# A change to a kernel

A Trainium2 kernel in raw Bass. Each change is traced through the code before it is run; then its result is given, and at the end why.

## The inputs

The reference program's inputs, by name, type and shape:

~~~text
x: float32 [8, 256, 128]
ctx_512: float32 [8, 64, 64]
L0_xattn_Wq: float32 [128, 128]
L0_xattn_bq: float32 [128]
L0_xattn_Wk: float32 [64, 128]
L0_xattn_bk: float32 [128]
L0_xattn_Wv: float32 [64, 128]
L0_xattn_bv: float32 [128]
L0_xattn_Wo: float32 [128, 128]
L0_xattn_bo: float32 [128]
L0_ffn_Wg: float32 [8, 128, 512]
L0_ffn_Wu: float32 [8, 128, 512]
L0_ffn_Wd: float32 [8, 512, 128]
~~~

## The kernel

This version passes the check below. Parts that the changes do not touch are left out, as marked.

~~~python
from contextlib import ExitStack
import concourse.bass as bass
from concourse import mybir
from concourse.alu_op_type import AluOpType as ALU
F32 = mybir.dt.float32
BF16 = mybir.dt.bfloat16
F16 = mybir.dt.float16
I32 = mybir.dt.int32
F32R = mybir.dt.float32r
ACT = mybir.ActivationFunctionType
AX = mybir.AxisListType
P = 128
EPS = 1e-5
X_SCALE = 256.0
W_TOP = 2.0 ** 13
def build(nc, x, ctx_in, Wq, bq, Wk, bk, Wv, bv, Wo, bo, Wg, Wu, Wd, out):
    B, LQ, D = x.shape
    _, LK, DC = ctx_in.shape
    E, _, F = Wg.shape
    H = 16
    DH = D // H
    SCALE = float(DH) ** -0.5
    T = LQ // P
    NT = B * T
    R = 4
    J = H // R
    PAIRS = H // 2
    VC = 2 * DH + 2
    CB = 512 // LQ
    NC = B // CB
    CH = CB * LQ
    FT = F // P
    WE = FT * P
    KT_TILES = B * LK // P
    assert D == P and 2 * LK == P and FT == 4 and CH == 512 and NT == 16
    with ExitStack() as es:
        def sb(name, shape, dt=F32):
            return es.enter_context(nc.sbuf_tensor(name, shape, dt))
        def sem(name):
            return es.enter_context(nc.semaphore(name))
        x_sb = sb("x_sb", [P, NT, D])
        ctx_sb = sb("ctx_sb", [P, KT_TILES, DC])
        wq_sb = sb("wq_sb", [P, D])
        wk_sb = sb("wk_sb", [DC + 1, D])
        wv_sb = sb("wv_sb", [DC + 1, D])
        wo_sb = sb("wo_sb", [P, D])
        bq_sb = sb("bq_sb", [P, 1])
        bo_sb = sb("bo_sb", [P, D])
        w32 = sb("w32", [P, 3, E, WE])
        w16 = sb("w16", [P, 6, E, WE], F16)
        w_op = sb("w_op", [P, R, 3, 32])
        wk_op = sb("wk_op", [DC + 1, R, 3, 32])
        bq_op = sb("bq_op", [P, R])
        ident_op = sb("ident_op", [P, R, 3, 32])
        ident = sb("ident", [P, P])
# ... lines 56 to 61 stand in the diff
        rstd = sb("rstd", [P, NT])
        vare = sb("vare", [P, NT])
        xn = sb("xn", [P, 8, D])
# ... lines 65 to 67 left out
        xh = sb("xh", [P, NC, CH], F16)
        xl = sb("xl", [P, NC, CH], F16)
        ctxT = sb("ctxT", [DC + 1, B, 2, LK])
        q_hi = sb("q_hi", [P, B - CB, LQ], F32R)
        q_lo = sb("q_lo", [P, B - CB, LQ], F32R)
        q_all = w16[:, :, :, :].rearrange("p m e f -> p (m e f)").bitcast(F32R)[:, 0:R * (B - CB) * LQ].rearrange(
            "p (r b q) -> p r b q", r=R, b=B - CB)
        k_rows = sb("k_rows", [P, R, B, LK], F32R)
        v_res = sb("v_res", [P, B, PAIRS, DH])
        v_part = [sb(f"v_part{n}", [P, B, PAIRS, VC], BF16) for n in range(3)]
        q_op = sb("q_op", [P, 2, R, LQ], F32R)
        k_op = [sb(f"k_op{i}", [P, R, J * LK], F32R) for i in range(2)]
        nmax = [sb(f"nmax{i}", [P, 2, T, J]) for i in range(2)]
        nmax_parts = [sb(f"nmax_parts{i}", [P, 2, T, 32]) for i in range(2)]
        prob = [sb(f"prob{i}", [P, 4, LQ]) for i in range(2)]
        p_hi = [sb(f"p_hi{i}", [P, 4, LQ], F16) for i in range(2)]
        p_lo = [sb(f"p_lo{i}", [P, 4, LQ], F16) for i in range(2)]
        rsum = sb("rsum", [P, T, PAIRS, 2])
        o_sb = sb("o_sb", [P, T, H, DH])
        oT = sb("oT", [P, LQ])
        wmaxe = sb("wmaxe", [P, 3, E])
        wmax = sb("wmax", [P, 3])
        wmaxd = sb("wmaxd", [3, 4])
# ... lines 91 to 94 left out
        h32 = [prob[i // 2][:, 2 * (i % 2):2 * (i % 2) + 2, :].rearrange("p r q -> p (r q)") for i in range(4)]
        hh = [p_hi[i // 2][:, 2 * (i % 2):2 * (i % 2) + 2, :].rearrange("p r q -> p (r q)") for i in range(4)]
        hl = [p_lo[i // 2][:, 2 * (i % 2):2 * (i % 2) + 2, :].rearrange("p r q -> p (r q)") for i in range(4)]
# ... lines 98 to 103 stand in the diff
        X2_BANK = (1, 5, 5, 5)
        U = 2 * B
        s_x = [sem(f"x_loaded{c}") for c in range(NC)]
        s_bo, s_rep = sem("bo_loaded"), sem("weight_columns_repeated")
        s_wsc = sem("weights_scaled")
# ... lines 109 to 115 stand in the diff
        s_ctxT_ps, s_ctxT, s_kT_ps, s_v_ps = sem("ctxT_in_psum"), sem("ctxT_copied"), sem("kT_in_psum"), sem("v_in_psum")
        s_kh, s_kl = sem("k_hi_ready"), sem("k_lo_ready")
        s_v1, s_vr, s_v2, s_v3 = sem("v_part1"), sem("v_residue"), sem("v_part2"), sem("v_part3")
        s_bqs = sem("query_scaled")
        s_st, s_mv, s_ve, s_rstd, s_xn = sem("ln1_stats"), sem("ln1_mean_var"), sem("ln1_var_eps"), sem("ln1_rstd"), sem("ln1_rows")
        s_xnT_ps, s_xnT, s_xbo = sem("xnT_in_psum"), sem("xnT_copied"), sem("x_plus_bo")
        s_q_ps, s_qh, s_ql = sem("q_in_psum"), sem("q_hi_ready"), sem("q_lo_ready")
        s_qop = [[sem(f"q_operand_loaded{i}_{h}") for h in range(2)] for i in range(2)]
        s_kop = sem("k_operand_ready")
        s_s_ps, s_nm, s_nmh, s_nml = sem("scores_in_psum"), sem("max_ready"), sem("max_hi"), sem("max_parts")
        s_nmT_ps, s_nmT = sem("maxT_in_psum"), sem("maxT_copied")
        s_st_ps, s_p, s_ph, s_pl = sem("shifted_in_psum"), sem("prob_ready"), sem("prob_hi"), sem("prob_lo")
        s_o_ps, s_rs, s_o = sem("out_in_psum"), sem("sums_inverted"), sem("out_normed")
        s_oT_ps, s_oT, s_wo_ps, s_x1 = sem("oT_in_psum"), sem("oT_copied"), sem("wo_in_psum"), sem("x1_ready")
        s_wmax, s_wmT_ps, s_wm1, s_wd = sem("weight_max"), sem("weight_maxT_in_psum"), sem("weight_max_all"), sem("weight_max_diag")
        s_wb_ps, s_fac = sem("weight_max_in_psum"), sem("factors")
        s_wh, s_wl = sem("weights_hi"), sem("weights_lo")
        s_st2, s_mv2, s_ve2, s_rstd2, s_xn2 = sem("ln2_stats"), sem("ln2_mean_var"), sem("ln2_var_eps"), sem("ln2_rstd"), sem("ln2_rows")
        s_x2_ps, s_xh, s_xl = sem("x2T_in_psum"), sem("x2T_hi"), sem("x2T_lo")
        s_g, s_u, s_sg, s_h, s_hh, s_hl, s_d = (sem("gate_in_psum"), sem("up_in_psum"), sem("silu_ready"), sem("h_ready"),
                                                sem("h_hi"), sem("h_lo"), sem("down_added"))
        s_yT, s_y_ps, s_y, s_out = sem("yT_ready"), sem("y_in_psum"), sem("y_ready"), [sem(f"rows_stored{i}") for i in range(2)]
        x_view = x.rearrange("b (p t) d -> p b t d", t=T)
        out_view = out.rearrange("b (p t) d -> p b t d", t=T)
        x_by_b = x_sb[:, :, :].rearrange("p (b t) d -> p b t d", t=T)
        c_view = ctx_in.rearrange("(n m) k d -> (m k) n d", n=KT_TILES)
        w_view = [Wg.rearrange("e p f -> p e f"), Wu.rearrange("e p f -> p e f"),
                  Wd.rearrange("e (t p) d -> p e t d", p=P)]
# ... lines 144 to 159 stand in the diff
                for r in range(R):
                    rows, b0 = slice(32 * r, 32 * r + 32), CB * (c - 1)
                    for n, src in enumerate((q_hi, q_hi, q_lo)):
                        sp.dma_start(q_all[32 * n:32 * n + 32, r, b0:b0 + CB, :].bitcast(F32),
                                     src[rows, b0:b0 + CB, :].bitcast(F32)).then_inc(s_qall[c - 1], 16)
            def query_operand(b, i, h):
                sp.wait_ge(s_st_ps, b * 2 + (h - 3))
                sp.dma_start(q_op[0:3 * 32, i, 2 * h:2 * h + 2, :].bitcast(F32),
                             q_all[0:3 * 32, 2 * h:2 * h + 2, bass.ds(b - CB, 1), :].rearrange("p r a q -> p r (a q)").bitcast(F32)
                             ).then_inc(s_qop[i][h], 16)
            def chunk_operands(b):
                for i in range(2):
# ... lines 172 to 179 stand in the diff
            sp.wait_ge(s_qall[1], 16 * 3 * R)
            sp.wait_ge(s_qall[2], 16 * 3 * R)
            with sp.Fori(1, B // 2) as n:
                chunk_operands(n * 2)
            for c in range(NC):
                sp.wait_ge(s_y, c + 1)
                sp.dma_start(out_view[:, CB * c:CB * c + CB],
                             y_sb[c % 2].rearrange("p (b t d) -> p b t d", b=CB, t=T)).then_inc(s_out[c % 2], 16)
            for i in range(2):
                sp.wait_ge(s_out[i], 16 * NC // 2)
        @block.gpsimd
        def _(pool):
            pool.memset(ident[:, :], 0.0).then_inc(s_cst, 1)
            pool.wait_ge(s_cst, 1)
            pool.affine_select(out=ident[:, :], in_=ident[:, :], compare_op=ALU.not_equal, fill=1.0, base=0,
                               pattern=[[-1, P]], channel_multiplier=1).then_inc(s_ident, 1)
            pool.memset(half_c[:, :], -0.5).then_inc(s_cst, 1)
            pool.memset(k_rows[:, :, :, :].bitcast(F32), 1.0).then_inc(s_pset, 1)
            for n in range(3):
                pool.memset(v_part[n][:, :, :, :].rearrange("p b r c -> p (b r c)").bitcast(F32), 0.0).then_inc(s_pset, 1)
            for i in range(2):
                pool.memset(nmax_parts[i][:, :, :, :], 0.0).then_inc(s_pset, 1)
            pool.wait_ge(s_cst, 2)
            def root(c):
                pool.wait_ge(s_ve, c + 1)
                pool.tensor_tensor(rstd[:, 4 * c:4 * c + 4], vare[:, 4 * c:4 * c + 4], half_c[:, :], ALU.pow).then_inc(s_rstd, 1)
            def add_bo(c):
# ... lines 207 to 220 stand in the diff
                    pool.wait_ge(s_o_ps, u - 1)
# ... lines 222 to 230 stand in the diff
            def weights_low(e):
                for m in range(3):
                    pool.wait_ge(s_wh, e * 3 + (m + 1))
# ... lines 234 to 239 stand in the diff
                weights_low(e)
            for c in range(2, NC):
# ... lines 242 to 254 stand in the diff
            act.wait_ge(s_wq, 16)
            nc.scalar.mul(w_op[:, :, :, :], wq_sb[:, :].rearrange("p (r a d) -> p r a d", r=R, a=1).to_broadcast([P, R, 3, 32]), SCALE).then_inc(s_bqs, 1)
            act.wait_ge(s_bq_ps, 1)
            nc.scalar.mul(bq_op[0:3 * 32, :], ps[0:3 * 32, 4, 0:R], SCALE).then_inc(s_bqs, 1)
            def key_high(r):
                act.wait_ge(s_kT_ps, r + 1)
                if r == 0:
                    act.wait_ge(s_pset, 1)
                nc.scalar.copy(k_rows[0:3 * 32, r, :, :], ps[0:3 * 32, r, :].rearrange("p (b k) -> p b k", k=LK)).then_inc(s_kh, 1)
            def rows_T(c):
                act.wait_ge(s_xnT_ps, c + 1)
                nc.scalar.copy(xnT[c % 2][:, :], ps[:, XT_BANK[c], :]).then_inc(s_xnT, 1)
            def query_high(c):
                act.wait_ge(s_q_ps, R + c)
                nc.scalar.activation(q_hi[:, CB * (c - 1):CB * c, :], ps[:, Q_BANK[R + c - 1], :].rearrange("p (b q) -> p b q", q=LQ),
                                     ACT.Identity, bias=bqs[:, 0:1]).then_inc(s_qh, 1)
            def first_query_high(r):
                act.wait_ge(s_q_ps, r + 1)
                nc.scalar.activation(q_op[0:3 * 32, :, r, :], ps[0:3 * 32, Q_BANK[r], :].rearrange("p (b q) -> p b q", q=LQ),
# ... lines 274 to 276 left out
            rows_T(0)
            nc.scalar.mul(bqs[:, :], bq_sb[:, :], SCALE).then_inc(s_bqs, 1)
            act.wait_ge(s_bqs, 2)
            nc.scalar.mul(wq_sb[:, :], wq_sb[:, :], SCALE).then_inc(s_bqs, 1)
            key_high(2)
            key_high(3)
            act.wait_ge(s_bqs, 4)
            for r in range(R):
                first_query_high(r)
            rows_T(1)
            act.wait_ge(s_v_ps, 1)
            act.wait_ge(s_pset, 4)
            for n in range(2):
                for j in range(2):
                    half = slice(LK * j, LK * j + LK)
                    nc.scalar.copy(v_part[0][half, 4 * n:4 * n + 4, :, DH * j:DH * j + DH].rearrange("p b r d -> p (b r) d"),
                                   ps[half, 2 + n, :].rearrange("p (r j d) -> p r j d", j=2, d=DH)[:, :, j, :]).then_inc(s_v1, 1)
            query_high(1)
            rows_T(2)
            query_high(2)
            act.wait_ge(s_vr, 4)
            for j in range(2):
# ... lines 299 to 310 stand in the diff
                    act.wait_ge(s_pl, u - 1)
                nc.scalar.activation(prob[h][:, :, :], ps[:, ST_BANK:ST_BANK + 2, :].rearrange("p r (t q) -> p (r t) q", t=2),
                                     ACT.Exp).then_inc(s_p, 1)
# ... lines 314 to 318 left out
            def out_T(b):
                act.wait_ge(s_oT_ps, b + 1)
                nc.scalar.copy(oT[:, :], ps[:, OT_BANK, 0:LQ]).then_inc(s_oT, 1)
            def slot(u, b, v, at):
                exps(u, v % 2, at >= 2)
                if at + 1 < U:
                    shift_rows(u + 1, (v + 1) // 2 % 2, (v + 1) % 2)
# ... lines 326 to 339 stand in the diff
                    weight_high(m, e)
# ... lines 341 to 353 stand in the diff
            def high(i, u):
                act.wait_ge(s_h, i + 1)
                nc.scalar.copy(hh[u], h32[u]).then_inc(s_hh, 1)
            def body(e, fresh, split=False):
                for u in range(FT):
                    i = e * FT + u
# ... lines 360 to 364 left out
                            act.wait_ge(s_d, i - 4)
                        high(i - 1, (u - 1) % 4)
# ... lines 367 to 372 stand in the diff
            body(E - 1, False)
            for c in range(1, NC):
                body(E * c, False)
                if c + 1 < NC:
                    rows_high(c + 1)
                with act.Fori(E * c + 1, E * c + E) as e:
                    body(e, False)
            act.wait_ge(s_d, NC * E * FT - 4)
            high(NC * E * FT - 1, 3)
        @block.vector
# ... lines 383 to 397 stand in the diff
                    nc.vector.bn_stats(stats[:, t, :], x_sb[:, t, :]).then_inc(s_st, 1)
                for t in range(4 * c, 4 * c + 4):
                    dve.wait_ge(s_st, t + 1)
                    nc.vector.bn_aggr(mv[:, t, :], stats[:, t, :]).then_inc(s_mv, 1)
                dve.wait_ge(s_mv, 4 * c + 4)
                nc.vector.tensor_scalar(vare[:, 4 * c:4 * c + 4], mv[:, 4 * c:4 * c + 4, 1], EPS, None, ALU.add).then_inc(s_ve, 1)
            def norm_rows(c):
                dve.wait_ge(s_rstd, c + 1)
                if c >= 2:
                    dve.wait_ge(s_xnT_ps, c - 1)
                for t in range(4 * c, 4 * c + 4):
                    nc.vector.tensor_scalar(xn[:, t % 8, :], x_sb[:, t, :], mv[:, t, 0:1], rstd[:, t:t + 1], ALU.subtract, ALU.mult).then_inc(s_xn, 1)
            def key_low(r):
                dve.wait_ge(s_kh, r + 1)
                nc.vector.tensor_tensor(k_rows[32:64, r, :, :], ps[32:64, r, :].rearrange("p (b k) -> p b k", k=LK),
                                        k_rows[32:64, r, :, :].bitcast(F32), ALU.subtract).then_inc(s_kl, 1)
            def first_query_low(r):
                dve.wait_ge(s_qh, r + 1)
                nc.vector.scalar_tensor_tensor(out=q_op[64:96, :, r, :], in0=ps[64:96, Q_BANK[r], :].rearrange("p (b q) -> p b q", q=LQ),
                                               scalar=bq_op[64:96, r:r + 1], in1=q_op[64:96, :, r, :].bitcast(F32),
                                               op0=ALU.add, op1=ALU.subtract).then_inc(s_ql, 1)
            def query_low(c):
                dve.wait_ge(s_qh, R + c)
                nc.vector.scalar_tensor_tensor(out=q_lo[:, CB * (c - 1):CB * c, :], in0=ps[:, Q_BANK[R + c - 1], :].rearrange("p (b q) -> p b q", q=LQ),
                                               scalar=bqs[:, 0:1], in1=q_hi[:, CB * (c - 1):CB * c, :].bitcast(F32),
                                               op0=ALU.add, op1=ALU.subtract).then_inc(s_ql, 1)
            def key_operand(u, b, i, h, reuse):
                if reuse:
                    dve.wait_ge(s_st_ps, u - 3)
                nc.vector.tensor_tensor(k_op[i][:, 2 * h:2 * h + 2, :].rearrange("p r (j k) -> p r j k", j=J),
                                        k_rows[:, 2 * h:2 * h + 2, bass.ds(b, 1), :].bitcast(F32).to_broadcast([P, 2, J, LK]),
                                        k_mask[:, :].unsqueeze(1).unsqueeze(3).to_broadcast([P, 2, J, LK]), ALU.mult).then_inc(s_kop, 1)
# ... lines 430 to 438 left out
            def value_last():
                dve.wait_ge(s_v2, 2)
                for j in range(2):
                    half = slice(LK * j, LK * j + LK)
                    nc.vector.tensor_tensor(v_part[2][half, :, :, DH * j:DH * j + DH].rearrange("p b r d -> p (b r) d"),
                                            v_res[half, :, :, :].rearrange("p b r d -> p (b r) d"),
                                            v_part[1][half, :, :, DH * j:DH * j + DH].rearrange("p b r d -> p (b r) d"),
# ... lines 446 to 455 left out
            def norm_out(b):
                dve.wait_ge(s_o_ps, b * 2 + 2)
                o_ps = ps[:, O_BANK, 0:T * PAIRS * VC].rearrange("p (t r c) -> p t r c", t=T, c=VC)
                nc.vector.reciprocal(rsum[:, :, :, :], o_ps[:, :, :, 2 * DH:VC]).then_inc(s_rs, 1)
                dve.wait_ge(s_rs, b + 1)
                for t in range(T):
                    nc.vector.tensor_tensor(o_sb[:, t, :, :].rearrange("p (r j) d -> p r j d", j=2),
                                            o_ps[:, t, :, 0:2 * DH].rearrange("p r (j d) -> p r j d", j=2),
                                            rsum[:, t, :, :].unsqueeze(3).to_broadcast([P, PAIRS, 2, DH]), ALU.mult).then_inc(s_o, 1)
            def residual(b):
                dve.wait_ge(s_wo_ps, b + 1)
                nc.vector.tensor_tensor(x1[:, bass.ds(b * T, T), :], ps[:, OT_BANK, LQ:2 * LQ].rearrange("p (t d) -> p t d", t=T),
                                        xbo[:, bass.ds(b * T, T), :], ALU.add).then_inc(s_x1, 1)
            def weight_scale(m, e):
                nc.vector.tensor_scalar(w32[:, m, bass.ds(e, 1), :], w32[:, m, bass.ds(e, 1), :], wscale[:, m:m + 1], None, ALU.mult).then_inc(s_wsc, 1)
            def weights_low0():
                for m in range(3):
# ... lines 473 to 478 stand in the diff
                for t in range(4):
                    nc.vector.bn_aggr(mv[:, t, :], stats[:, t, :]).then_inc(s_mv2, 1)
                dve.wait_ge(s_mv2, c * 4 + 4)
                nc.vector.tensor_scalar(vare[:, 4 * c:4 * c + 4], mv[:, 0:4, 1], EPS, None, ALU.add).then_inc(s_ve2, 1)
                if c > 0:
                    dve.wait_ge(s_x2_ps, c)
            def norm2_rows(c):
                dve.wait_ge(s_rstd2, c + 1)
                for t in range(4):
                    nc.vector.tensor_scalar(xn[:, t, :], x1[:, c * 4 + t, :], mv[:, t, 0:1], rstd[:, c * 4 + t:c * 4 + t + 1],
                                            ALU.subtract, ALU.mult).then_inc(s_xn2, 1)
            def rows_low(c):
                dve.wait_ge(s_xh, c + 1)
                nc.vector.scalar_tensor_tensor(out=xl[:, c, :], in0=ps[:, X2_BANK[c], :], scalar=X_SCALE,
                                               in1=xh[:, c, :], op0=ALU.mult, op1=ALU.subtract).then_inc(s_xl, 1)
            def weights_max(e):
                nc.vector.tensor_reduce(wmaxe[:, :, bass.ds(e, 1)], w32[:, :, bass.ds(e, 1), :], AX.X, ALU.max,
                                        apply_absolute_value=True).then_inc(s_wme, 1)
            def slot(u, b, v, at):
                if v % 2 == 1 and at >= 5:
                    residual(b - 2)
                if v % 2 == 1 and at >= 3:
                    norm_out(b - 1)
                if at + 2 < U:
                    row_max(u + 2, v % 2)
# ... lines 504 to 554 stand in the diff
            dve.wait_ge(s_wm1, 1)
            nc.vector.tensor_scalar(wmaxd[:, 0:3], ident[0:3, 0:3], wmaxd[:, 3:4], None, ALU.mult).then_inc(s_wd, 1)
            dve.wait_ge(s_wb_ps, 1)
            nc.vector.tensor_scalar(wmax[:, :], ps[:, 0, LQ:LQ + 3], 1e-30, 1e30, ALU.max, ALU.min).then_inc(s_wm1, 1)
            dve.wait_ge(s_wm1, 2)
            nc.vector.tensor_scalar(wexp[:, :].bitcast(I32), wmax[:, :].bitcast(I32), 0x7F800000, None, ALU.bitwise_and).then_inc(s_wm1, 1)
            dve.wait_ge(s_wm1, 3)
# ... lines 562 to 564 left out
            nc.vector.tensor_scalar(fac[:, 0:1], wexp[:, 0:1], 1.0 / (W_TOP * X_SCALE), None, ALU.mult).then_inc(s_wm1, 1)
            nc.vector.tensor_scalar(fac[:, 1:2], fac[:, 4:5], 0.5 / (W_TOP * X_SCALE), None, ALU.mult).then_inc(s_wm1, 1)
            nc.vector.tensor_scalar(fac[:, 3:4], wexp[:, 0:1], wexp[:, 1:2], 2.0 / W_TOP, ALU.mult, ALU.mult).then_inc(s_wm1, 1)
            dve.wait_ge(s_wm1, 8)
            nc.vector.tensor_scalar(fac[:, 2:3], fac[:, 3:4], wexp[:, 2:3], None, ALU.mult).then_inc(s_fac, 1)
# ... lines 570 to 581 stand in the diff
                nc.vector.scalar_tensor_tensor(out=h32[u], in0=ps[:, 2 + u % 2, :], scalar=fac[:, 1:2],
                                               in1=sg[u], op0=ALU.mult, op1=ALU.mult).then_inc(s_h, 1)
# ... lines 584 to 586 left out
            def y_out(c):
                dve.wait_ge(s_d, (c + 1) * (E * FT))
# ... lines 589 to 597 left out
            def body(e, fresh=False, c=None, split=False):
                for u in range(FT):
                    i = e * FT + u
# ... lines 601 to 605 left out
                    if c is not None:
                        if u == 1 and c > 0:
                            y_out(c - 1)
                        if u == 1 and c + 1 < NC:
                            norm2(c + 1)
                        if u == 2 and c + 1 < NC:
                            norm2_rows(c + 1)
                if c is not None:
                    if c > 0:
                        y_add(c - 1)
# ... lines 616 to 621 stand in the diff
            for c in range(1, NC):
                body(E * c, False, c)
                with dve.Fori(E * c + 1, E * c + E) as e:
                    body(e)
            low(NC * E * FT - 1, 3)
            y_out(NC - 1)
            y_add(NC - 1)
# ... lines 629 to 634 stand in the diff
            mm.then_inc(s_ctxT_ps, 1)
            pe.wait_ge(s_rep, 2)
            pe.wait_ge(s_bqr, 16)
            for r in range(R):
                mm = nc.tensor.matmul(ps[0:3 * 32, 4, r:r + 1], ident_op[:, r, :, :].rearrange("p a d -> p (a d)"), bq_sb[:, :], start=True, stop=True)
            mm.then_inc(s_bq_ps, 1)
            def keys(r):
                nc.tensor.matmul(ps[0:3 * 32, r, :], wk_op[:, r, :, :].rearrange("p a d -> p (a d)"), ctxT[:, :, 0, :], start=True, stop=True).then_inc(s_kT_ps, 1)
            def rows_T(c):
                pe.wait_ge(s_xn, 4 * c + 4)
                for t in range(4):
                    mm = nc.tensor.transpose(ps[:, XT_BANK[c], P * t:P * t + P], xn[:, (4 * c + t) % 8, :], ident[:, :])
                mm.then_inc(s_xnT_ps, 1)
            def first_queries(r):
                nc.tensor.matmul(ps[0:3 * 32, Q_BANK[r], :], w_op[:, r, :, :].rearrange("p a d -> p (a d)"), xnT[0][:, :], start=True, stop=True).then_inc(s_q_ps, 1)
            def queries(c):
                pe.wait_ge(s_xnT, c + 1)
                nc.tensor.matmul(ps[:, Q_BANK[R + c - 1], :], wq_sb[:, :], xnT[c % 2][:, :], start=True, stop=True).then_inc(s_q_ps, 1)
            def scores(u, i, h, reuse):
# ... lines 654 to 656 left out
                for t in range(T):
                    for r in range(2):
                        mm = nc.tensor.matmul(ps[:, 2 * h + r, J * LK * t:J * LK * (t + 1)], q_op[0:3 * 32, i, 2 * h + r, P * t:P * t + P],
                                              k_op[i][0:3 * 32, 2 * h + r, :], start=True, stop=True)
                mm.then_inc(s_s_ps, 1)
            def maxima_T(u, h):
                pe.wait_ge(s_nml, u + 1)
                for r in range(2):
                    for t in range(T):
                        mm = nc.tensor.transpose(ps[0:32, 2 * h, LQ * r + P * t:LQ * r + P * t + P], nmax_parts[h][:, r, t, :], ident[:, :])
                mm.then_inc(s_nmT_ps, 1)
            def shifted(u, i, h, reuse):
# ... lines 669 to 671 left out
                for r in range(2):
                    for t in range(2):
                        mm = nc.tensor.matmul(ps[:, ST_BANK + r, LQ * t:LQ * t + LQ], k_op[i][:, 2 * h + r, P * t:P * t + P],
                                              q_op[:, i, 2 * h + r, :], start=True, stop=True)
                mm.then_inc(s_st_ps, 1)
            def values(u, b, h, reuse):
                pe.wait_ge(s_ph, u + 1)
                pe.wait_ge(s_pl, u + 1)
                if reuse and h == 0:
                    pe.wait_ge(s_o, b * T)
                for t in range(T):
                    for r in range(4):
                        c0 = (t * PAIRS + 4 * h + r) * VC
                        terms = [(p_hi, 0), (p_hi, 1), (p_hi, 2), (p_lo, 0), (p_lo, 1), (p_lo, 2)]
                        for k, (part, n) in enumerate(terms):
                            mm = nc.tensor.matmul(ps[:, O_BANK, c0:c0 + VC], part[h][:, r, P * t:P * t + P],
                                                  v_part[n][:, bass.ds(b, 1), 4 * h + r, :].rearrange("p a c -> p (a c)"),
                                                  start=(k == 0), stop=(k == len(terms) - 1))
                mm.then_inc(s_o_ps, 1)
            def out_T(b):
                pe.wait_ge(s_o, b * T + T)
                for t in range(T):
                    mm = nc.tensor.transpose(ps[:, OT_BANK, P * t:P * t + P], o_sb[:, t, :, :].rearrange("p h d -> p (h d)"), ident[:, :])
                mm.then_inc(s_oT_ps, 1)
            def project(b):
                pe.wait_ge(s_oT, b + 1)
# ... lines 698 to 703 stand in the diff
                    if at >= 2:
                        pe.wait_ge(s_qop[1 - i][h], n * 16 + 16 * i)
                    scores(u + 2, 1 - i, h, True)
                if at + 1 < U:
                    shifted(u + 1, (v + 1) // 2 % 2, (v + 1) % 2, True)
                if h == 0 and at >= 4:
                    project(b - 2)
                if at >= 1:
                    values(u - 1, b - 1 + h, 1 - h, h == 1 and at >= 3)
                if at + 2 < U:
                    maxima_T(u + 2, h)
                if h == 1 and at >= 3:
                    out_T(b - 1)
            pe.wait_ge(s_ctxT, 2)
            pe.wait_ge(s_vset, 1)
            keys(0)
            keys(1)
            rows_T(0)
# ... lines 722 to 724 left out
            pe.wait_ge(s_bqs, 2)
            for r in range(R):
                first_queries(r)
# ... lines 728 to 733 stand in the diff
            for b in range(B):
# ... lines 735 to 747 stand in the diff
            queries(3)
            pe.wait_ge(s_ql, R + NC - 1)
# ... lines 750 to 753 left out
            for u in range(4):
                slot(u, u // 2, u, u, 0)
# ... lines 756 to 771 stand in the diff
                nc.tensor.matmul(dst, ws_hi, hi, start=start, stop=False)
                nc.tensor.matmul(dst, ws_hi, lo, start=False, stop=False)
                return nc.tensor.matmul(dst, ws_lo, hi, start=False, stop=stop)
            def gate_up(i, c, e, u, fresh, arriving):
# ... lines 776 to 780 left out
                three(ps[:, u % 2, :], 0, e, cols, xh[:, c, :], xl[:, c, :], True, True).then_inc(s_g, 1)
# ... lines 782 to 785 left out
                three(ps[:, 2 + u % 2, :], 1, e, cols, xh[:, c, :], xl[:, c, :], True, True).then_inc(s_u, 1)
# ... lines 787 to 789 left out
            def body(c, e, first=False, arriving=False):
                fresh = c == 0 and first
                for u in range(FT):
                    i = (c * E + e) * FT + u
                    gate_up(i, c, e, u, fresh and u < 2, arriving and u == 0)
                    if u < 2:
                        if not fresh:
                            down(i - 2, (E - 1) if first else e - 1, u + 2, False, first and u == 1)
# ... lines 798 to 803 left out
            def rows_back(c):
                pe.wait_ge(s_yT, c + 1)
                if c > 0:
                    pe.wait_ge(s_y, c)
# ... lines 808 to 826 stand in the diff
                    rows2_T(c + 1)
                with pe.Fori(1, E) as e:
                    body(c, e, arriving=(c == 0))
            last = NC * E * FT
            down(last - 2, E - 1, 2, False, False)
            down(last - 1, E - 1, 3, False, True)
            rows_back(NC - 1)
# ... lines 834 to 849 left out
~~~

## The check

Each version is built for the chip and then run in the instruction-level simulator with its race detector on. The run must end, and the outputs must be finite and agree with the reference within bounds. A version can fail by a data race, a semaphore race, a deadlock, NaN or inf, wrong values, a read of memory that it has not written, or a refusal by the build. The simulator fills memory that was never written with NaN and refuses most reads of bytes that still belong to an earlier tile. The race detector takes semaphore waits and drains, with what follows from them, as order. Queue order serves between TensorE's matmuls and transposes, except in the row-tile case below; on another engine it does not order a compute instruction's write after an earlier compute instruction's read, whatever the distance. It also counts as data races, when nothing orders them, two engines on one PSUM bank and 32-partition quadrant, reads included; two matmuls from different row tiles of one tiling mode into one bank and quadrant; and two Pool instructions in which different Q7 cores both read or both write the same 16 partitions, the cores being counted from each operand's start partition. A wait on an engine's compute instruction covers its earlier compute instructions. Most reads of SBUF or PSUM bytes last written under another tensor's name are refused, padding included.

## Change 1, to the kernel above

~~~diff
--- before.py
+++ after.py
@@ -56,6 +56,7 @@
         k_mask = sb("k_mask", [P, J])
         ones3 = sb("ones3", [3, P])
         half_c = sb("half_c", [P, 4])
+        silu_c = sb("silu_c", [P, 4])
         bqs = sb("bqs", [P, 1])
         stats = sb("stats", [P, NT, 6])
         mv = sb("mv", [P, NT, 2])
@@ -98,6 +99,8 @@
         yT = v_res[:, :, :, :].rearrange("p b r d -> p (b r d)")
         y_sb = [sb("y_sb", [P, CH])[:, :], xn[:, 4:8, :].rearrange("p t d -> p (t d)")]
         ps = es.enter_context(nc.psum_tensor("ps", [P, 8, 512], F32))
+        s_table = sem("table_loaded")
+        WARM = 16
         ST_BANK, O_BANK, OT_BANK = 4, 6, 7
         XT_BANK = (6, 4, 6, 4)
         Q_BANK = (4, 5, 7, 6, 5, 7, 5)
@@ -109,7 +112,7 @@
         s_wme = sem("expert_weight_max")
         s_qall = [sem(f"query_rows_loaded{c}") for c in range(1, NC)]
         s_ctx, s_wq, s_small = sem("ctx_loaded"), sem("wq_loaded"), sem("small_loaded")
-        s_w = sem("ffn_weights_loaded")
+        s_w = [sem(f"ffn_weights_loaded{n}") for n in range(E // 2)]
         s_ident, s_cst, s_pset, s_vset, s_mask = (sem("identity_set"), sem("constants_set"), sem("operands_cleared"), sem("ones_set"),
                                                   sem("mask_set"))
         s_bq_ps, s_bqr, s_wv, s_wo = sem("bq_in_psum"), sem("bq_loaded"), sem("wv_loaded"), sem("wo_loaded")
@@ -144,16 +147,29 @@
         block = es.enter_context(nc.Block())
         @block.sync
         def _(sp):
-            sp.dma_start(x_by_b[:, 0:CB], x_view[:, 0:CB]).then_inc(s_x[0], 16)
+            def rows(c):
+                sp.dma_start(x_by_b[:, CB * c:CB * c + CB], x_view[:, CB * c:CB * c + CB]).then_inc(s_x[c], 16)
+            def weights(e):
+                for m in range(3):
+                    dst = w32[:, m, e:e + 2, :]
+                    if m == 2:
+                        dst = dst.rearrange("p e (t d) -> p e t d", t=FT)
+                    sp.dma_start(dst, w_view[m][:, e:e + 2]).then_inc(s_w[e // 2], 16)
+            sp.dma_start(ctx_sb[:, :, :], c_view).then_inc(s_ctx, 16)
+            rows(0)
+            sp.dma_start(wk_sb[0:DC, :], Wk).then_inc(s_small, 16)
+            sp.dma_start(wk_sb[DC:DC + 1, :], bk.rearrange("(a d) -> a d", a=1)).then_inc(s_small, 16)
+            sp.dma_start(bq_sb[:, :], bq.rearrange("(d a) -> d a", a=1)).then_inc(s_bqr, 16)
             sp.dma_start(wq_sb[:, :], Wq).then_inc(s_wq, 16)
-            for c in range(1, NC):
-                sp.dma_start(x_by_b[:, CB * c:CB * c + CB], x_view[:, CB * c:CB * c + CB]).then_inc(s_x[c], 16)
+            rows(1)
+            sp.dma_start(wv_sb[0:DC, :], Wv).then_inc(s_wv, 16)
+            sp.dma_start(wv_sb[DC:DC + 1, :], bv.rearrange("(a d) -> a d", a=1)).then_inc(s_wv, 16)
+            rows(2)
+            rows(3)
+            for e in range(0, E, 2):
+                weights(e)
+            sp.dma_start(bo_sb[:, :], bo.partition_broadcast(P)).then_inc(s_bo, 16)
             sp.dma_start(wo_sb[:, :], Wo).then_inc(s_wo, 16)
-            def weights(m):
-                dst = w32[:, m, :, :]
-                if m == 2:
-                    dst = dst.rearrange("p e (t d) -> p e t d", t=FT)
-                sp.dma_start(dst, w_view[m]).then_inc(s_w, 16)
             def query_rows(c):
                 sp.wait_ge(s_qh, R + c)
                 sp.wait_ge(s_ql, R + c)
@@ -172,8 +188,6 @@
                     for h in range(2):
                         query_operand(b + i, i, h)
             query_rows(1)
-            for m in range(3):
-                weights(m)
             query_rows(2)
             query_rows(3)
             sp.wait_ge(s_qall[0], 16 * 3 * R)
@@ -207,14 +221,11 @@
                 pool.wait_ge(s_xn, 4 * c + 4)
                 pool.tensor_tensor(xbo[:, 4 * c:4 * c + 4, :], x_sb[:, 4 * c:4 * c + 4, :],
                                    bo_sb[:, :].unsqueeze(1).to_broadcast([P, 4, D]), ALU.add).then_inc(s_xbo, 1)
-            root(0)
-            root(1)
+            for c in range(NC):
+                root(c)
             pool.wait_ge(s_bo, 16)
-            add_bo(0)
-            for c in range(2, NC):
-                root(c)
-                add_bo(c - 1)
-            add_bo(NC - 1)
+            for c in range(NC):
+                add_bo(c)
             def prob_low(u, h, reuse):
                 pool.wait_ge(s_ph, u + 1)
                 if reuse:
@@ -222,9 +233,10 @@
                 pool.tensor_tensor(p_lo[h][:, :, :], prob[h][:, :, :], p_hi[h][:, :, :], ALU.subtract).then_inc(s_pl, 1)
             for h in range(2):
                 prob_low(h, h, False)
-            with pool.Fori(1, B) as b:
+            with pool.Fori(1, B - 2) as b:
                 for h in range(2):
                     prob_low(b * 2 + h, h, True)
+            prob_low(U - 4, 0, True)
             def root2(c):
                 pool.wait_ge(s_ve2, c + 1)
                 pool.tensor_tensor(rstd[:, 4 * c:4 * c + 4], vare[:, 4 * c:4 * c + 4], half_c[:, :], ALU.pow).then_inc(s_rstd2, 1)
@@ -234,6 +246,8 @@
                     pool.tensor_tensor(w16[:, 3 + m, bass.ds(e, 1), :], w32[:, m, bass.ds(e, 1), :], w16[:, m, bass.ds(e, 1), :],
                                        ALU.subtract).then_inc(s_wl, 1)
             root2(0)
+            for u in range(U - 3, U):
+                prob_low(u, u % 2, True)
             weights_low(1)
             root2(1)
             with pool.Fori(2, E) as e:
@@ -242,13 +256,8 @@
                 root2(c)
         @block.scalar
         def _(act):
-            act.dma_start(ctx_sb[:, :, :], c_view).then_inc(s_ctx, 16)
-            act.dma_start(wk_sb[0:DC, :], Wk).then_inc(s_small, 16)
-            act.dma_start(wk_sb[DC:DC + 1, :], bk.rearrange("(a d) -> a d", a=1)).then_inc(s_small, 16)
-            act.dma_start(bq_sb[:, :], bq.rearrange("(d a) -> d a", a=1)).then_inc(s_bqr, 16)
-            act.dma_start(wv_sb[0:DC, :], Wv).then_inc(s_wv, 16)
-            act.dma_start(wv_sb[DC:DC + 1, :], bv.rearrange("(a d) -> a d", a=1)).then_inc(s_wv, 16)
-            act.dma_start(bo_sb[:, :], bo.partition_broadcast(P)).then_inc(s_bo, 16)
+            act.wait_ge(s_cst, 2)
+            nc.scalar.activation(silu_c[:, :], half_c[:, :], ACT.Exp).then_inc(s_table, 1)
             act.wait_ge(s_ctxT_ps, 1)
             for m in range(2):
                 nc.scalar.copy(ctxT[0:DC, :, m, :], ps[0:DC, 7, :].rearrange("p (b k) -> p b k", k=LK)).then_inc(s_ctxT, 1)
@@ -299,12 +308,13 @@
                 half = slice(LK * j, LK * j + LK)
                 nc.scalar.copy(v_part[1][half, :, :, DH * j:DH * j + DH].rearrange("p b r d -> p (b r) d"),
                                v_res[half, :, :, :].rearrange("p b r d -> p (b r) d")).then_inc(s_v2, 1)
-            rows_T(3)
-            query_high(3)
             def shift_rows(u, i, h):
                 act.wait_ge(s_nmT_ps, u + 1)
                 nc.scalar.copy(q_op[3 * 32:P, i, 2 * h:2 * h + 2, :],
                                ps[0:32, 2 * h, :].rearrange("p (r q) -> p r q", r=2)).then_inc(s_nmT, 1)
+            shift_rows(0, 0, 0)
+            rows_T(3)
+            query_high(3)
             def exps(u, h, reuse):
                 act.wait_ge(s_st_ps, u + 1)
                 if reuse:
@@ -326,14 +336,21 @@
                 if v % 2 == 0 and at >= 4:
                     out_T(b - 2)
                 high_part(u, v % 2, at >= 2)
-            shift_rows(0, 0, 0)
+            def rows_high(c):
+                act.wait_ge(s_x2_ps, c + 1)
+                nc.scalar.activation(xh[:, c, :], ps[:, X2_BANK[c], :], ACT.Copy, scale=X_SCALE).then_inc(s_xh, 1)
             for u in range(4):
                 slot(u, u // 2, u, u)
             with act.Fori(1, U // 4 - 1) as n:
                 for v in range(4):
                     slot(n * 4 + v, n * 2 + v // 2, v, 4 + v)
-            for u in range(U - 4, U):
-                slot(u, u // 2, u % 4, u)
+            slot(U - 4, B - 2, 0, U - 4)
+            slot(U - 3, B - 2, 1, U - 3)
+            slot(U - 2, B - 1, 2, U - 2)
+            rows_high(0)
+            slot(U - 1, B - 1, 3, U - 1)
+            act.wait_ge(s_table, 1)
+            nc.scalar.activation(silu_c[:, :], half_c[:, :], ACT.Silu).then_inc(s_table, 1)
             out_T(B - 2)
             def weights(e):
                 for m in range(3):
@@ -341,13 +358,7 @@
             def weight_high(m, e):
                 act.wait_ge(s_wsc, e * 3 + (m + 1))
                 nc.scalar.copy(w16[:, m, bass.ds(e, 1), :], w32[:, m, bass.ds(e, 1), :]).then_inc(s_wh, 1)
-            def rows_high(c):
-                act.wait_ge(s_x2_ps, c + 1)
-                nc.scalar.activation(xh[:, c, :], ps[:, X2_BANK[c], :], ACT.Copy, scale=X_SCALE).then_inc(s_xh, 1)
-            rows_high(0)
-            act.wait_ge(s_fac, 1)
             weights(0)
-            out_T(B - 1)
             def silu(i, u):
                 act.wait_ge(s_g, i + 1)
                 nc.scalar.activation(sg[u], ps[:, u % 2, :], ACT.Silu, scale=fac[:, 0:1]).then_inc(s_sg, 1)
@@ -367,6 +378,7 @@
                     if split and u < 3:
                         weight_high(u, e + 1)
             body(0, True, True)
+            out_T(B - 1)
             rows_high(1)
             with act.Fori(1, E - 1) as e:
                 body(e, False, True)
@@ -383,15 +395,10 @@
         def _(dve):
             nc.vector.memset(ctxT[DC:DC + 1, :, :, :], 1.0).then_inc(s_vset, 1)
             nc.vector.memset(ones3[:, :], 1.0).then_inc(s_vset, 1)
-            dve.wait_ge(s_small, 32)
-            nc.vector.tensor_copy(wk_op[:, :, :, :], wk_sb[:, :].rearrange("p (r a d) -> p r a d", r=R, a=1).to_broadcast([DC + 1, R, 3, 32])).then_inc(s_rep, 1)
             dve.wait_ge(s_ident, 1)
             nc.vector.tensor_copy(ident_op[:, :, :, :], ident[:, :].rearrange("p (r a d) -> p r a d", r=R, a=1).to_broadcast([P, R, 3, 32])).then_inc(s_rep, 1)
             nc.vector.tensor_reduce(k_mask[0:3 * 32, :], ident[0:3 * 32, :].rearrange("p (a j d) -> p j a d", j=J, d=DH), AX.XY, ALU.add).then_inc(s_mask, 1)
             nc.vector.tensor_reduce(k_mask[3 * 32:P, :], ident[3 * 32:P, :].rearrange("p (n c) -> p c n", c=J), AX.X, ALU.add).then_inc(s_mask, 1)
-            dve.wait_ge(s_pset, 4)
-            for j in range(2):
-                nc.vector.memset(v_part[0][LK * j:LK * j + LK, :, :, 2 * DH + j], 1.0).then_inc(s_vset, 1)
             def norm_stats(c):
                 dve.wait_ge(s_x[c], 16)
                 for t in range(4 * c, 4 * c + 4):
@@ -473,6 +480,7 @@
                     dve.wait_ge(s_wh, m + 1)
                     nc.vector.tensor_tensor(w16[:, 3 + m, 0, :], w32[:, m, 0, :], w16[:, m, 0, :], ALU.subtract).then_inc(s_wl, 1)
             def norm2(c):
+                dve.wait_ge(s_x1, CB * (c + 1))
                 for t in range(4):
                     nc.vector.bn_stats(stats[:, t, :], x1[:, c * 4 + t, :]).then_inc(s_st2, 1)
                 dve.wait_ge(s_st2, c * 4 + 4)
@@ -504,51 +512,54 @@
                 if at + 4 < U:
                     key_operand(u + 4, b + 2, v // 2, v % 2, True)
             norm_stats(0)
+            dve.wait_ge(s_small, 32)
+            nc.vector.tensor_copy(wk_op[:, :, :, :], wk_sb[:, :].rearrange("p (r a d) -> p r a d", r=R, a=1).to_broadcast([DC + 1, R, 3, 32])).then_inc(s_rep, 1)
+            dve.wait_ge(s_pset, 4)
+            for j in range(2):
+                nc.vector.memset(v_part[0][LK * j:LK * j + LK, :, :, 2 * DH + j], 1.0).then_inc(s_vset, 1)
             norm_rows(0)
             key_low(0)
+            norm_stats(1)
             key_low(1)
-            norm_stats(1)
+            norm_stats(2)
             key_low(2)
+            norm_rows(1)
             key_low(3)
             dve.wait_ge(s_mask, 2)
             dve.wait_ge(s_kl, R)
             key_operand(0, 0, 0, 0, False)
+            norm_stats(3)
             first_query_low(0)
             first_query_low(1)
             key_operand(1, 0, 0, 1, False)
             first_query_low(2)
             first_query_low(3)
-            norm_rows(1)
+            norm_rows(2)
             dve.wait_ge(s_pset, 6)
             row_max(0, 0)
+            norm_rows(3)
             value_residue()
             query_low(1)
-            norm_stats(2)
-            norm_rows(2)
             row_max(1, 1)
             query_low(2)
             value_last()
-            norm_stats(3)
-            norm_rows(3)
             query_low(3)
             key_operand(2, 1, 1, 0, False)
             key_operand(3, 1, 1, 1, False)
             for u in range(4):
                 slot(u, u // 2, u, u)
             dve.wait_ge(s_xbo, NC)
-            dve.wait_ge(s_w, 16 * 3)
+            for n in range(E // 2):
+                dve.wait_ge(s_w[n], 48)
             with dve.Fori(1, U // 4 - 1) as n:
                 for v in range(4):
                     slot(n * 4 + v, n * 2 + v // 2, v, 4 + v)
                     weights_max(n * 4 + (v - 4))
             slot(U - 4, B - 2, 0, U - 4)
+            norm2(0)
+            slot(U - 3, B - 2, 1, U - 3)
             dve.wait_ge(s_wme, E)
             nc.vector.tensor_reduce(wmax[:, :], wmaxe[:, :, :], AX.X, ALU.max).then_inc(s_wmax, 1)
-            slot(U - 3, B - 2, 1, U - 3)
-            slot(U - 2, B - 1, 2, U - 2)
-            dve.wait_ge(s_x1, CB)
-            norm2(0)
-            slot(U - 1, B - 1, 3, U - 1)
             norm2_rows(0)
             dve.wait_ge(s_wmT_ps, 1)
             nc.vector.tensor_reduce(wmaxd[:, 3:4], ps[0:3, 0, 0:P], AX.X, ALU.max).then_inc(s_wm1, 1)
@@ -570,12 +581,11 @@
             dve.wait_ge(s_fac, 1)
             for m in range(3):
                 weight_scale(m, 0)
+            slot(U - 1, B - 1, 3, U - 1)
             rows_low(0)
+            weights_low0()
             residual(B - 2)
             norm_out(B - 1)
-            weights_low0()
-            residual(B - 1)
-            dve.wait_ge(s_x1, B)
             def hidden(i, u):
                 dve.wait_ge(s_u, i + 1)
                 dve.wait_ge(s_sg, i + 1)
@@ -616,6 +626,7 @@
                     if c + 1 < NC:
                         rows_low(c + 1)
             body(0, True, 0, True)
+            residual(B - 1)
             with dve.Fori(1, E - 1) as e:
                 body(e, split=True)
             body(E - 1)
@@ -629,6 +640,8 @@
         @block.tensor
         def _(pe):
             pe.wait_ge(s_ident, 1)
+            for _ in range(WARM):
+                nc.tensor.transpose(ps[:, 5, 0:P], ident[:, :], ident[:, :])
             pe.wait_ge(s_ctx, 16)
             for n in range(KT_TILES):
                 mm = nc.tensor.transpose(ps[0:DC, 7, P * n:P * n + P], ctx_sb[:, n, :], ident[:, :])
@@ -698,6 +711,11 @@
                 for t in range(T):
                     mm = nc.tensor.matmul(ps[:, OT_BANK, LQ + D * t:LQ + D * t + D], oT[:, P * t:P * t + P], wo_sb[:, :], start=True, stop=True)
                 mm.then_inc(s_wo_ps, 1)
+            def rows2_T(c):
+                pe.wait_ge(s_xn2, c * 4 + 4)
+                for t in range(4):
+                    mm = nc.tensor.transpose(ps[:, X2_BANK[c], P * t:P * t + P], xn[:, t, :], ident[:, :])
+                mm.then_inc(s_x2_ps, 1)
             def slot(u, b, v, at, n):
                 i, h = v // 2, v % 2
                 if at + 2 < U:
@@ -728,6 +746,8 @@
             pe.wait_ge(s_ql, 1)
             rows_T(1)
             pe.wait_ge(s_ql, 2)
+            pe.wait_ge(s_bqs, 4)
+            queries(1)
             scores(0, 0, 0, False)
             pe.wait_ge(s_kl, R)
             pe.wait_ge(s_wv, 32)
@@ -735,13 +755,11 @@
                 mm = nc.tensor.matmul(ps[:, 2 + b // 4, P * (b % 4):P * (b % 4) + P], ctxT[:, b, :, :].rearrange("p m k -> p (m k)"),
                                       wv_sb[:, :], start=True, stop=True)
             mm.then_inc(s_v_ps, 1)
-            pe.wait_ge(s_bqs, 4)
-            queries(1)
             pe.wait_ge(s_ql, R)
+            rows_T(2)
+            queries(2)
             pe.wait_ge(s_vr, 4)
             scores(1, 0, 1, False)
-            rows_T(2)
-            queries(2)
             maxima_T(0, 0)
             rows_T(3)
             pe.wait_ge(s_ql, R + 1)
@@ -756,16 +774,17 @@
             with pe.Fori(1, U // 4 - 1) as n:
                 for v in range(4):
                     slot(n * 4 + v, n * 2 + v // 2, v, 4 + v, n)
-            for u in range(U - 4, U - 1):
-                slot(u, u // 2, u % 4, u, U // 4 - 1)
+            slot(U - 4, B - 2, 0, U - 4, U // 4 - 1)
+            slot(U - 3, B - 2, 1, U - 3, U // 4 - 1)
             pe.wait_ge(s_wmax, 1)
             nc.tensor.transpose(ps[0:3, 0, 0:P], wmax[:, :], ident[:, :]).then_inc(s_wmT_ps, 1)
+            rows2_T(0)
+            slot(U - 2, B - 1, 2, U - 2, U // 4 - 1)
+            pe.wait_ge(s_wd, 1)
+            nc.tensor.matmul(ps[:, 0, LQ:LQ + 3], ones3[0:3, :], wmaxd[0:3, 0:3], start=True, stop=True).then_inc(s_wb_ps, 1)
             slot(U - 1, B - 1, 3, U - 1, U // 4 - 1)
-            def rows2_T(c):
-                pe.wait_ge(s_xn2, c * 4 + 4)
-                for t in range(4):
-                    mm = nc.tensor.transpose(ps[:, X2_BANK[c], P * t:P * t + P], xn[:, t, :], ident[:, :])
-                mm.then_inc(s_x2_ps, 1)
+            project(B - 2)
+            values(U - 1, B - 1, 1, False)
             def three(dst, m, e, cols, hi, lo, start, stop):
                 ws_hi = w16[:, m, bass.ds(e, 1), cols].rearrange("p a c -> p (a c)")
                 ws_lo = w16[:, 3 + m, bass.ds(e, 1), cols].rearrange("p a c -> p (a c)")
@@ -808,19 +827,14 @@
                 for t in range(4):
                     mm = nc.tensor.transpose(ps[:, 6, P * t:P * t + P], yT[:, P * t:P * t + P], ident[:, :])
                 mm.then_inc(s_y_ps, 1)
-            rows2_T(0)
-            pe.wait_ge(s_wd, 1)
-            nc.tensor.matmul(ps[:, 0, LQ:LQ + 3], ones3[0:3, :], wmaxd[0:3, 0:3], start=True, stop=True).then_inc(s_wb_ps, 1)
-            project(B - 2)
-            values(U - 1, B - 1, 1, False)
-            out_T(B - 1)
-            project(B - 1)
-            pe.wait_ge(s_x1, B)
             pe.wait_ge(s_xl, 1)
             for c in range(NC):
                 if c > 0:
                     pe.wait_ge(s_xl, c + 1)
                 body(c, 0, first=True, arriving=(c == 0))
+                if c == 0:
+                    out_T(B - 1)
+                    project(B - 1)
                 if c > 0:
                     rows_back(c - 1)
                 if c + 1 < NC:
~~~

### Trace

1. Hunks, in order.
 - New `silu_c` [P,4], `s_table` and `WARM`; `s_w` becomes a list of `E // 2`.
 - SP takes every load, with FFN weights in pairs of experts.
 - Pool: all `root`, then all `add_bo`; `prob_low` is split around `root2(0)`.
 - ACT: loses its DMAs, gains Exp and Silu on `silu_c`; `shift_rows(0,0,0)`, `rows_high(0)` and `out_T(B-1)` move; the `s_fac` wait goes.
 - DVE: head and tail reordered; `norm2` waits on `s_x1`; `residual(B-1)` follows body 0.
 - PE: warm transposes into bank 5, `queries(1)` and `queries(2)` earlier, `rows2_T(0)` before slot 14, `out_T(B-1)` and `project(B-1)` after body 0; the `s_x1` wait goes.

2. Sizes. H=16 and D=128 give DH=8, VC=18. NT=16 and CH=512 fit T=2, LQ=256, B=8, CB=2, NC=4, U=16. `weights_max(n*4 + (v-4))` for n=1,2 gives 0..7, so E=8.

3. Loads. Each `s_w[n]` gets three DMAs, 48, and DVE waits for 48 on all four. `s_small` and `s_wv` reach 32, as their waiters ask. The slice `w_view[2][:, e:e+2]` is p,2,4,128 and matches the rearranged `dst`. SP has no wait ahead of these loads, so none can be stuck.

4. Table tile. `act.wait_ge(s_cst, 2)` follows the `half_c` memset, so Exp reads written bytes. The Silu overwrite waits `s_table` 1, which orders the two ACT writes. No other engine touches `silu_c`. Four fp32 in SBUF are a legal operand.

5. Warm transposes read `ident` after `s_ident` and write bank 5, columns 0:128. Nobody reads those. The next writer is `first_queries(1)`, also TensorE, with start=True; TensorE writes land in issue order, as the Trainium skill's PSUM page states.

6. Head, PSUM reuse. `rows_T(1)` takes bank 4 after `s_ql` 1, the last read of query 0. `queries(1)` takes bank 5 after `s_ql` 2. `rows_T(2)` (bank 6) and `queries(2)` (bank 7) come after `s_ql` 4, past queries 3 and 2. `rows_T(3)` takes bank 4, last read by ACT `rows_T(1)`; `queries(1)` already waited `s_xnT` 2. `queries(3)` in bank 5 waits `s_ql` R+1. Banks 2,3 pass to `scores(1)` after `s_vr` 4.

7. Can the head lock? PE stops in `queries(2)` at `s_xnT` 3. ACT reaches `rows_T(2)` after `s_v_ps` 1 and `query_high(1)`, both already issued by PE. DVE's `norm_rows(2)` needs `s_xnT_ps` 1 and `norm_rows(3)` needs 2; both precede. `shift_rows(0,0,0)` waits for `maxima_T(0,0)`, which needs `row_max(0,0)` and `s_vr` 4, and ACT's part for `s_vr` (the `s_v1` copies) is earlier. `query_low(3)` then follows `query_high(3)`. Pool's roots need only `s_ve`. The body of `row_max` is left out. No cycle in the printed lines.

8. `xn` rows: `norm_rows(2)` overwrites 0..3 after `s_xnT_ps` 1, `norm_rows(3)` overwrites 4..7 after 2. `norm2_rows(0)` overwrites 0..3 last read by `rows_T(2)`; `query_low(3)` waited on a chain through `s_xnT_ps` 4. Ordered.

9. DVE no longer calls `slot(U-2)`. With at=14, v=2 the odd branches fail, 14+2<16 is false and 14+4<16 is false. The dropped call was empty.

10. `norm2(0)` after slot 12: `s_x1` must reach 2. Residuals at 5,7,9,11 handled 0..3. `norm2(1)` needs 4 and has it. `norm2(3)` needs 8; it runs in the c=2 body, long after `residual(7)`.

11. Pool split. Fori b=1..5 covers u=2..11, then 12, then 13,14,15: each once, h = u%2. `root2(0)` needs `s_ve2` from `norm2(0)`, which depends on DVE slot 12, which needs `scores(14)` in PE slot 12; there `values(11)` needs `s_pl` 12, already given. PE slot 13 needs `s_pl` 13, given by `prob_low(12)` before `root2(0)`. PE slot 14 needs 14, from u=13 after `root2(0)`. No loop.

12. Tail on PE. The `wmax` transpose writes bank 0 after slot 13. Its last reader, ACT `shift_rows(14)`, feeds the q_op rows that `shifted(14)` reads in slot 13; that wait is in a left-out line. `rows2_T(0)` writes bank 1, whose scores were read by `row_max(14)`; `maxima_T(14)` waited `s_nml` 15. It needs `s_xn2` 4, hence `root2(0)`: available.

13. ACT's `rows_high(0)` sits between slots 14 and 15. Slot 14 needs `s_st_ps` 15, `s_nmT_ps` 16 and `s_oT_ps` 6, all from PE slot 13. PE slot 14 then needs ACT slot 14's `s_oT` 6 and `s_ph` 14. `s_wd` is met without slot 15 of any engine. DVE slot 15 needs `s_wo_ps` 6 and `s_o_ps` 14, both from PE slot 14. PE slot 15 waits `s_o` 14 from it.

14. Bank 7. `residual(5)` precedes `norm_out(6)`, whose `s_o` gates `out_T(6)`. `residual(6)` precedes `norm_out(7)`, whose `s_o` 16 gates `out_T(7)`. `project` waits ACT's read through `s_oT`. `weights_low0` before `residual(6)` waits `s_wh`, and ACT reaches it after `out_T(6)`, released by DVE slot 15.

15. Body 0. PE `out_T(7)` comes after four units. ACT copies it after its body 0, then `rows_high(1)`; PE `project(7)` then `rows2_T(1)`; DVE `rows_low(1)` at the end of its body waits `s_xh` 2, then `residual(7)`. Each step is issued ahead of its waiter. Does `down` use bank 7 by then? Its bank is in left-out lines; nothing printed shows it.

16. Aliases and removed waits. `h32` on `prob`, `hh` on `p_hi`: `hidden(0)` follows `norm_out(7)`, which waited `s_o_ps` 16, and `values(15)` waited `s_pl` 16. `w16` over `q_all`: `weight_scale` follows `row_max(15)`, after scores that waited the last q_op loads. ACT's lost `s_fac` wait is covered by `s_wsc`, issued after `dve.wait_ge(s_fac, 1)`. PE's lost `s_x1` wait: bank 1 and bank 0 readers are covered by `s_xl` 1.

17. Forecast: no fault follows from the printed lines. The riskiest new access is `out_T(B-1)` into bank 7 after body 0; `pe.wait_ge(s_o, b * T + T)` closes it against `residual(6)`, with the unseen bank of `down` the remaining doubt. A pass is expected.

Verdict before the run: it passes the check (chance of passing: 79 in 100).

### Result

The version passed the check.

## Why change 1 passed

A near version deadlocked:

~~~text
DeadlockException: Deadlock detected!
simulate(): machine quiescent with 26 timeline(s) still parked — deadlock:
  core 0 I-1295: parked on SemWait { wait: SyncWait { sync_type: semaphore, id: 183, ant_name: Some("ln2_rstd"), wait_mode: sem_ge_imm, wait_value: Some(1), wait_reg: None }, receive_overhead_ns: 7 }
  core 0 I-182: parked on SemWait { wait: SyncWait { sync_type: semaphore, id: 197, ant_name: Some("y_ready"), wait_mode: sem_ge_imm, wait_value: Some(1), wait_reg: None }, receive_overhead_ns: 0 }
[cut]
~~~

From that version to this one:

~~~diff
--- before.py
+++ after.py
@@ -234,8 +234,8 @@
             for h in range(2):
                 prob_low(h, h, False)
-            with pool.Fori(1, B - 1) as b:
+            with pool.Fori(1, B - 2) as b:
                 for h in range(2):
                     prob_low(b * 2 + h, h, True)
-            prob_low(U - 2, 0, True)
+            prob_low(U - 4, 0, True)
             def root2(c):
                 pool.wait_ge(s_ve2, c + 1)
@@ -247,5 +247,6 @@
                                        ALU.subtract).then_inc(s_wl, 1)
             root2(0)
-            prob_low(U - 1, 1, True)
+            for u in range(U - 3, U):
+                prob_low(u, u % 2, True)
             weights_low(1)
             root2(1)
@@ -346,6 +347,6 @@
             slot(U - 4, B - 2, 0, U - 4)
             slot(U - 3, B - 2, 1, U - 3)
+            slot(U - 2, B - 1, 2, U - 2)
             rows_high(0)
-            slot(U - 2, B - 1, 2, U - 2)
             slot(U - 1, B - 1, 3, U - 1)
             act.wait_ge(s_table, 1)
@@ -565,5 +566,4 @@
             dve.wait_ge(s_wm1, 1)
             nc.vector.tensor_scalar(wmaxd[:, 0:3], ident[0:3, 0:3], wmaxd[:, 3:4], None, ALU.mult).then_inc(s_wd, 1)
-            rows_low(0)
             dve.wait_ge(s_wb_ps, 1)
             nc.vector.tensor_scalar(wmax[:, :], ps[:, 0, LQ:LQ + 3], 1e-30, 1e30, ALU.max, ALU.min).then_inc(s_wm1, 1)
@@ -583,4 +583,5 @@
                 weight_scale(m, 0)
             slot(U - 1, B - 1, 3, U - 1)
+            rows_low(0)
             weights_low0()
             residual(B - 2)
~~~

The riskiest place is the slot tail, where Pool and ACT each put the second norm ahead of attention work. `root2(0)` gives `s_rstd2`, which `norm2_rows(0)`, then PE's `rows2_T(0)`, then ACT's `rows_high(0)` need in turn. So nothing ahead of `root2(0)` on Pool may need what ACT issues after `rows_high(0)`.

Here it holds: `prob_low(U - 4, 0, True)` is the last one before `root2(0)` and needs `s_ph` 13, from ACT slot 12. ACT also runs `slot(U - 2, B - 1, 2, U - 2)` before `rows_high(0)`.

The near version ran `prob_low(U - 2, 0, True)` before `root2(0)`. It waited `s_ph` 15, from ACT slot 14, which stood behind `rows_high(0)`; that closed a cycle. I-1295, parked on "ln2_rstd" at 1, matches DVE's `dve.wait_ge(s_rstd2, c + 1)` for c=0. "y_ready" at 1 is SP's output wait, downstream. The rest of the message is cut; the other members of the cycle come from the code.

By the printed lines either the Pool edit or the ACT edit alone would break this cycle (not run). The moved `rows_low(0)` is not part of it. The argument takes each engine's stream to hold at an unmet wait, whatever stands behind it.

The trace in hindsight. The forecast was right. Step 11 decided it, counting the Pool loop to u=11 and placing `root2(0)` after `prob_low(12)`; step 13 put ACT's slot 14 before `rows_high(0)`.

Step 13 is false in "ACT slot 14's s_oT 6 and s_ph 14": `values(13)` needs `s_ph` 14, which `high_part(13)` in ACT slot 13 gives; slot 14 gives 15. The conclusion stands, since slot 13 is earlier.

Steps 7, 12 and 15 rested partly on left-out lines: the body of `row_max`, the wait in `shifted`, and the bank of `down`. The pass settles these for the simulator's run, not for the chip.

To carry over. When work on a shared in-order engine is moved around a producer such as `root2(0)`, follow its consumers through every engine back to the waits issued before it, and check that none needs an instruction queued behind any of these consumers.
